# A change to a kernel

A Trainium2 kernel in raw Bass. Each change is traced through the code before it is run; then its result is given, and at the end why.

## The inputs

The reference program's inputs, by name, type and shape:

~~~text
x: float32 [8, 512, 256]
ctx_1024: float32 [8, 1601, 256]
L0_xattn_Wq: float32 [256, 256]
L0_xattn_bq: float32 [256]
L0_xattn_Wk: float32 [256, 256]
L0_xattn_bk: float32 [256]
L0_xattn_Wv: float32 [256, 256]
L0_xattn_bv: float32 [256]
L0_xattn_Wo: float32 [256, 256]
L0_xattn_bo: float32 [256]
L0_ffn_w_gate: float32 [704, 256]
L0_ffn_w_up: float32 [704, 256]
L0_ffn_w_down: float32 [256, 704]
~~~

## The kernel

This version passes the check below. Parts that the changes do not touch are left out, as marked.

~~~python
import concourse.bass as bass
from concourse import mybir
from contextlib import ExitStack
F32 = mybir.dt.float32
BF16 = mybir.dt.bfloat16
I32 = mybir.dt.int32
ALU = mybir.AluOpType
ACT = mybir.ActivationFunctionType
AX = mybir.AxisListType
B, S, E, T, H, D = 8, 512, 256, 1601, 16, 16
I = 704
NC2 = E // 128
QT = S // 128
# ... lines 14 to 18 left out
TP = 1602
# ... lines 20 to 22 left out
NB = 16
NF = (I + 127) // 128
FW = [128] * (I // 128) + ([I % 128] if I % 128 else [])
IH = I // 2
WP = 88
WT = I // WP
K_PARTS = [0, 0, 0, 1, 1, 2]
Q_PARTS = [0, 1, 2, 0, 1, 0]
NBLK = len(K_PARTS)
MAXROW = NBLK * D
# ... lines 33 to 49 left out
G_SPLITS = NC2 + len(CW)
def ring_jobs(mine):
    jobs = []
    for name, key in (x[:2] for x in PE_ORDER):
        for n, width in ((("gate", 2), ("up", 2)) if name == "gu" else ((name, 1),)):
            if n not in ("r", "pv", "pvT") and mine(n, key):
                jobs.append((n, key, width, "F" if n in ("attT", "o", "xqT", "gate", "up") else "P"))
    return jobs
def vector_takes(name, key):
    return name in ("o", "up")
A_JOBS = ring_jobs(lambda name, key: not vector_takes(name, key))
D_JOBS = ring_jobs(vector_takes)
class Ring:
    def __init__(self, jobs):
        self.index = {(n, k): i for i, (n, k, _, _) in enumerate(jobs)}
        self.kind = [f for _, _, _, f in jobs]
        self.banks, at = [], 0
# ... lines 67 to 70 left out
    def runs(self, it, i):
        return it.kind == "loop" or self.kind[i] == ("P" if it.kind == "first" else "F")
    def value(self, it, count):
        ran = sum(self.runs(it, i) for i in range(count))
        return ran if it.kind == "first" else it.b(self.n, self.n_p - self.n + ran)
    def done(self, it, name, key):
        return self.value(it, self.index[(name, key)] + 1)
# ... lines 78 to 83 left out
A = Ring(A_JOBS)
DR = Ring(D_JOBS)
class Iteration:
    def __init__(self, kind, i, ahead):
        self.kind, self.i, self.ahead = kind, i, ahead
# ... lines 89 to 92 left out
    def f(self, per, k):
        return self.b(per, k - per)
# ... lines 95 to 100 left out
FFN_FRONT = {0: [("max", 0)], 1: [("scales", 0)], 2: [("max", 1)], 3: [("scales", 1)], 4: [("power", 0)], 5: [("magic", 0)],
             16: [("power", 2)], 17: [("magic", 2)], 23: [("power", 3)], 24: [("magic", 3)]}
FFN_BACK = {8: [("power", 1), ("magic", 1)], 12: [("max", 2), ("scales", 2)], 21: [("max", 3), ("scales", 3)]}
# ... lines 104 to 109 left out
    before, stream = stream[:n0], stream[n0:]
# ... lines 111 to 125 left out
def ffn_jobs(n):
    jobs = []
    for t, at in enumerate(HQT_AT):
# ... lines 129 to 135 left out
R_SEQ = {"first": EARLY_ALL + R_BEFORE + [x for s in R_STEPS for x in s],
         "loop": [x for n in range(G_LAST - 1, STEPS) for x in [PVT_2] * (n == G_LAST + 1) + EARLY.get(n, [])]
         + R_BEFORE[:5] + [PVT_LAST] + R_BEFORE[5:] + [x for n, s in enumerate(R_STEPS) for x in s + ffn_jobs(n)],
         "last": [PVT_2, PVT_LAST] + [x for t in range(QT) for x in HQT[t] + [("down", t, 0)]]}
IN_FRONT = {"first": len(EARLY_ALL), "loop": len(EARLY_ALL) + 1, "last": 1}
class RRing:
    def __init__(self):
        self.index = {k: {x: i for i, x in enumerate(seq)} for k, seq in R_SEQ.items()}
        self.shift = {"first": 0, "loop": len(R_SEQ["first"]) % 3, "last": len(R_SEQ["first"]) % 3}
        assert len(R_SEQ["loop"]) % 3 == 0
        for k in ("first", "loop"):
# ... lines 147 to 149 left out
    def value(self, it, ran, jobs=lambda x: True):
        n = {k: sum(map(jobs, seq)) for k, seq in R_SEQ.items()}
        return ran if it.kind == "first" else it.b(n["loop"], n["first"] - n["loop"] + ran)
# ... lines 153 to 165 left out
def xattn_ffn(nc, x, ctx_in, wqT, wkT, wvT, woT, bq, bk, bv, bo, w_gate, w_up, w_down, out, scr_k, scr_q):
    es = ExitStack()
    with es:
# ... lines 169 to 172 left out
        def sem(name):
            return es.enter_context(nc.semaphore(name))
        ident = sb("ident", [128, 128])
        wq, wk, wv, wo = (sb(n, [128, NC2, E]) for n in ("wq", "wk", "wv", "wo"))
        one = sb("one", [128, 1])
        bqk, bvc = sb("bqk", [128, 2, NC2]), sb("bvc", [128, NC2])
        bvl, bob = sb("bvl", [128, NC2, 128]), sb("bob", [128, E])
        wguT = sb("wguT", [128, NC2, 2 * I])
# ... lines 181 to 183 left out
        ctxT = sb("ctxT", [128, NC2 * TP])
        cT = ctxT[:, :].rearrange("p (c n) -> p c n", c=NC2)
        kparts = sb("kparts", [128, 3 * TP], BF16)
        kp = kparts[:, :].rearrange("p (a n) -> p a n", a=3)
        qp = sb("qp", [128, NC2, 3, S], BF16)
        kstack = sb("kstack", [MAXROW + 3, H, TP], BF16)
        qstack = sb("qstack", [MAXROW + 3, H, S], BF16)
# ... lines 191 to 195 left out
        attTr = reg[:, 3216:3216 + NC2 * S].rearrange("p (c n) -> p c n", c=NC2)
        hqT = cin[:, 0:NF * 128].rearrange("p (f n) -> p f n", f=NF)
        mt = [cin[:, NF * 128 + I * j:NF * 128 + I * (j + 1)] for j in range(2)]
        kx = [(hb if j < 4 else reg)[:, 402 * j:402 * j + 401] for j in range(8)]
        ht = [hb[:, I * j:I * (j + 1)] for j in range(3)] + [cin[:, NF * 128 + 2 * I:NF * 128 + 3 * I]]
# ... lines 201 to 208 left out
        rowsT = sb("rowsT", [128, NC2, S])
# ... lines 210 to 213 left out
        ah, sh, rh = (sb(n, [128, QT, I // NB]) for n in ("ah", "sh", "rh"))
# ... lines 215 to 220 left out
        wraw = [ctxT[0:WP, 0:WT * E], kparts[0:WP, 0:2 * WT * E].bitcast(F32),
                qp[:, :, :, :].rearrange("p m a n -> p (m a n)")[:, 0:2 * NC2 * I].bitcast(F32)]
        wtmp = cin[:, 0:WT * E]
        st = ps("st", [128, 4, S])
        rb = ps("rb", [128, 3, S])
        pvb = ps("pvb", [128, S])
        s_const, s_ones, s_w, s_wraw, s_ctx, s_x = (sem(n) for n in ("s_const", "s_ones", "s_w", "s_wraw", "s_ctx", "s_x"))
        a_full, a_free, d_full, d_free = (sem(n) for n in ("a_full", "a_free", "d_full", "d_free"))
        r_full, r_free, ra_free = sem("r_full"), sem("r_free"), sem("ra_free")
        st_full, exp_done, pv_done, pvs_done = (sem(n) for n in ("st_full", "exp_done", "pv_done", "pvs_done"))
        v_link, vf_link, w_link, g_link = (sem(n) for n in ("v_link", "vf_link", "w_link", "g_link"))
        xn_ready, xb_ready, xq_ready = (sem(n) for n in ("xn_ready", "xb_ready", "xq_ready"))
        split_v, split_g = sem("split_v"), sem("split_g")
        k_scr = [sem("k_scr0"), sem("k_scr1"), sem("k_scr2")]
        q_scr, q_stack = sem("q_scr"), [sem("q_stack0"), sem("q_stack1"), sem("q_stack_rest")]
# ... lines 236 to 242 stand in the diff
        bvl_ready, bo_full, bo_ready = sem("bvl_ready"), sem("bo_full"), sem("bo_ready")
        s_out = sem("s_out")
        def need(eng, s, value):
            if not isinstance(value, int) or value > 0:
                eng.wait_ge(s, value)
        def iterations(eng, body):
            body(Iteration("first", 0, 0))
            with eng.Fori(0, B - 1) as i:
                body(Iteration("loop", i, 1))
            body(Iteration("last", 0, B))
        def ctx_piece(j, src):
            w = sum(KROWS[2 * j:2 * j + 2])
            return cT[:, :, KOFF[2 * j]:KOFF[2 * j] + w], src.rearrange("p (c n) -> p c n", c=NC2)[:, :, 0:w]
        WJOBS = [("gu", u, c, half) for u in range(2) for c in range(NC2) for half in range(2)] \
# ... lines 257 to 260 left out
        def _(sp):
            def loads(it):
                bi = it.i + it.ahead
                n0 = 2 * KROWS[0]
                sp.dma_start(xin[:, :, :], x[bi, :, :].rearrange("(t p) n -> p t n", p=128)).then_inc(s_x, 16)
                sp.dma_start(ctx_rows[0:KROWS[0], 0:2, :], ctx_in[bi, 0:n0, :].rearrange("(t p) n -> p t n", t=2)).then_inc(s_ctx, 16)
                sp.dma_start(ctx_rows[0:KROWS[2], 2:NKT, :], ctx_in[bi, n0:T, :].rearrange("(t p) n -> p t n", t=NKT - 2)).then_inc(s_ctx, 16)
            def body(it):
                def maxima_in(g, per=it.b):
                    sp.wait_ge(nmp_ready, per(NG, g + 1))
                    for a in range(3):
                        dst = qstack[MAXROW + a:MAXROW + a + 1, HG * g:HG * (g + 1), :]
                        sp.dma_start(dst, nmp[:, g % 2, a, :]).then_inc(nm_row[g], 16)
                if it.kind != "last":
                    if it.kind != "first":
                        sp.wait_ge(wq_done, 3)
                    loads(it)
                    if it.kind == "first":
                        for dst, src in ((bqk[:, 0, :], bq), (bqk[:, 1, :], bk), (bvc, bv)):
                            for c in range(NC2):
                                sp.dma_start(dst[:, c:c + 1], src[c * 128:(c + 1) * 128].rearrange("(p o) -> p o", o=1)).then_inc(s_w, 16)
                        for dst, src in ((wq, wqT), (wk, wkT), (wv, wvT), (wo, woT)):
                            sp.dma_start(dst[:, :, :], src.rearrange("(c p) n -> p c n", p=128)).then_inc(s_w, 16)
                        sp.dma_start(bob[:, :], bo.rearrange("(o n) -> o n", o=1).broadcast_to([128, E])).then_inc(s_w, 16)
                    def parts_out(m, p0, p1, n0, n1, s):
                        sp.dma_start(scr_k[m * 128 + p0:m * 128 + p1, :, n0:n1], kp[p0:p1, :, n0:n1]).then_inc(s, 16)
                    def q_out(m):
                        sp.wait_ge(split_g, it.b(G_SPLITS, m + 1))
                        sp.dma_start(scr_q[m * 128:(m + 1) * 128, :, :], qp[:, m, :, :]).then_inc(q_scr, 16)
                        sp.wait_ge(q_scr, it.b(32, 16 * (m + 1)))
                    def stack_in(g):
                        src = scr_k.rearrange("(h i) a n -> i h a n", i=D)
                        for blk, a in enumerate(K_PARTS):
                            sp.dma_start(kstack[blk * D:(blk + 1) * D, HG * g:HG * (g + 1), 0:T],
                                         src[:, HG * g:HG * (g + 1), a, :]).then_inc(k_stack[g], 16)
                    def q_in(h0, h1, s):
                        for blk, a in enumerate(Q_PARTS):
                            sp.dma_start(qstack[blk * D:(blk + 1) * D, h0:h1, :],
                                         scr_q.rearrange("(h i) a n -> i h a n", i=D)[:, h0:h1, a, :]).then_inc(s, 16)
                    if it.kind != "first":
                        maxima_in(NG - 1, it.f)
                    q_out(0)
                    q_in(0, HG, q_stack[0])
                    for n, w in enumerate(CW):
                        sp.wait_ge(split_v, it.b(4, n + 1))
                        parts_out(0, 0, HG * D, COFF[n], COFF[n] + w, k_scr[0])
                    sp.wait_ge(k_scr[0], it.b(64, 64))
                    stack_in(0)
                    parts_out(0, HG * D, 128, 0, T, k_scr[1])
                    q_out(1)
                    q_in(HG, 2 * HG, q_stack[1])
                    sp.wait_ge(k_scr[1], it.b(16, 16))
                    stack_in(1)
                    sp.wait_ge(split_g, it.b(G_SPLITS, G_SPLITS))
                    parts_out(1, 0, 128, 0, T, k_scr[2])
                    sp.wait_ge(k_scr[2], it.b(16, 16))
# ... lines 317 to 327 stand in the diff
                if it.kind == "last":
                    maxima_in(NG - 1, it.f)
# ... lines 330 to 335 stand in the diff
            sp.wait_ge(s_out, B * QT * 16)
        @block.tensor
        def _(pe):
            mm = nc.tensor.matmul
            def body(it):
                def a_begin(name, key):
                    need(pe, a_free, A.free(it, name, key))
                    return [st[:, n, :] for n in A.banks[A.index[(name, key)]]]
                def d_begin(name, key):
                    need(pe, d_free, DR.free(it, name, key))
                    return [st[:, 2 + n, :] for n in DR.banks[DR.index[(name, key)]]]
                def rows_T(bank, c, rows):
                    for t in range(QT):
                        last = nc.tensor.transpose(bank[:, t * 128:(t + 1) * 128], rows[:, t, c * 128:(c + 1) * 128], ident[:, :])
                    return last
                def transposed(name, c, rows):
                    bank, = a_begin(name, c)
                    rows_T(bank, c, rows).then_inc(a_full, 1)
# ... lines 354 to 361 left out
                def o(p):
                    if p == 0:
                        pe.wait_ge(a_free, A.done(it, "attT", 1))
                    bank, = d_begin("o", p)
                    for t in range(2):
                        rows = slice((2 * p + t) * 128, (2 * p + t + 1) * 128)
                        for c in range(NC2):
                            last = mm(bank[:, t * E:(t + 1) * E], attTr[:, c, rows], wo[:, c, :], start=(t == 0 and c == 0), stop=(c == NC2 - 1), skip_group_check=True)
                    last.then_inc(d_full, 1)
                def early(kind, j, o):
# ... lines 372 to 375 left out
                    if kind == "ctxT":
                        if j == 0:
                            pe.wait_ge(s_ctx, it.b(32, 32))
                        for kt in range(2 * j, min(2 * j + 2, NKT)):
                            for c in range(NC2):
# ... lines 381 to 384 left out
                    if kind == "q":
                        if j == 0:
                            if it.kind == "first":
                                pe.wait_ge(s_w, 11 * 16)
                            pe.wait_ge(r_free, RR.taken(it, ("xnT", 1, 0)))
                        for c in range(NC2):
                            last = mm(o, wq[:, c, j * 128:(j + 1) * 128], rowsT[:, c, :], start=(c == 0), stop=(c == NC2 - 1))
# ... lines 392 to 396 left out
                def k_piece(m, n, bank):
                    w = CW[n]
                    for c in range(NC2):
                        last = mm(bank[:, 0:w], wk[:, c, m * 128:(m + 1) * 128], cT[:, c, COFF[n]:COFF[n] + w], start=(c == 0), stop=(c == NC2 - 1))
                    return last
                def k(n):
                    bank, = a_begin("k", n)
                    k_piece(1, n, bank).then_inc(a_full, 1)
                def v_rows(j):
# ... lines 406 to 408 left out
                    for kt in range(2 * j, min(2 * j + 2, NKT)):
                        w = KROWS[kt]
                        for c in range(NC2):
                            last = mm(bank[0:w, (kt % 2) * E:(kt % 2 + 1) * E], cT[:, c, KOFF[kt]:KOFF[kt] + w], wv[:, c, :],
                                      start=(kt % 2 == 0 and c == 0), stop=(c == NC2 - 1), skip_group_check=True)
                    last.then_inc(a_full, 1)
                def gate_up(t, fill):
                    if t == 0:
                        pe.wait_ge(a_free, A.done(it, "xqT", 1))
                    n = 0
                    for name, ring_begin, full, first in (("gate", a_begin, a_full, 0), ("up", d_begin, d_full, I)):
                        banks = ring_begin(name, t)
                        for half in range(2):
                            for c in range(NC2):
                                last = mm(banks[half][:, 0:IH], rowsT[:, c, t * 128:(t + 1) * 128],
                                          wguT[:, c, first + half * IH:first + (half + 1) * IH], start=(c == 0), stop=(c == NC2 - 1))
                                if half == 1 and c == 1:
                                    last.then_inc(full, 1)
                                fill(GU_R[t][n])
                                n += 1
                def r_job(job):
# ... lines 430 to 433 left out
                    elif it.kind != "first":
                        pe.wait_ge(r_free, RR.value(it, prior, lambda x: x[0] != "hqT"))
                    o = rb[:, RR.bank(it, job), :]
                    if kind in ("xnT", "ctxT", "q", "k"):
                        last = early(kind, g, o)
                    elif kind == "max":
                        u, n2 = divmod(j, len(CW))
                        hd, t = HG * g + u // QT, u % QT
                        if j == 0:
                            pe.wait_ge(k_stack[g], it.b(NBLK * 16, NBLK * 16))
                            if g < 3:
                                pe.wait_ge(q_stack[g], it.b(NBLK * 16, NBLK * 16))
                        last = mm(o[:, 0:CW[n2]], qstack[0:MAXROW, hd, t * 128:(t + 1) * 128],
                                  kstack[0:MAXROW, hd, COFF[n2]:COFF[n2] + CW[n2]], start=True, stop=True)
                    elif kind == "nm":
# ... lines 449 to 455 stand in the diff
                    elif kind == "down":
                        pe.wait_ge(ra_free, RR.taken(it, ("hqT", g, 1)))
                        for f in range(NF):
                            last = mm(o[:, 0:E], hqT[0:FW[f], f, :], wdT[0:FW[f], f, :], start=(f == 0), stop=(f == NF - 1))
                    else:
                        pe.wait_ge(pvs_done, it.f(NG, g + 1) if g >= NG - 2 else it.b(NG, g + 1))
                        for t in range(QT):
                            last = nc.tensor.transpose(o[:, t * 128:(t + 1) * 128], pvs[:, t * 128:(t + 1) * 128], ident[:, :])
                    last.then_inc(r_full, 1)
                def scores(n, pair, per):
                    g, kt = divmod(n, NKT)
                    job = 2 * n + pair
                    if n == 0:
                        need(pe, a_free, A.all_done(it))
                        need(pe, d_free, DR.all_done(it))
# ... lines 471 to 474 left out
                    for h in range(2):
                        hd = HG * g + 2 * pair + h
                        last = mm(st[0:KROWS[kt], 2 * pair + h, :], kstack[:, hd, KOFF[kt]:KOFF[kt] + KROWS[kt]], qstack[:, hd, :], start=True, stop=True)
                    last.then_inc(st_full, 1)
                def weighted(n, per):
# ... lines 480 to 483 left out
                    if n == 0:
                        pe.wait_ge(a_free, A.done(it, "v", 6))
# ... lines 486 to 500 left out
                if it.kind == "first":
                    pe.wait_ge(s_const, 1)
# ... lines 503 to 505 left out
                    for c in range(NC2):
                        last = mm(st[:, 0, 0:E], bvl[:, c, :], wo[:, c, :], start=(c == 0), stop=(c == NC2 - 1))
                    last.then_inc(bo_full, 1)
                    pe.wait_ge(bo_ready, 1)
                else:
                    for job in EARLY[G_LAST - 1] if it.kind == "loop" else []:
                        r_job(job)
                    for n in range(G_LAST, STEPS):
                        jobs = [PVT_2] if n == G_LAST + 1 else []
                        step(n, it.f, jobs + (EARLY.get(n, []) if it.kind == "loop" else []))
                    pe.wait_ge(exp_done, it.b(2 * STEPS, -1))
                todo = list(R_BEFORE if it.kind != "last" else [])
                def fill(n):
                    for _ in range(min(n, len(todo))):
                        r_job(todo.pop(0))
                steps_p = {"k": k, "v": v_rows}
                steps_f = {"attT": attT, "o": o, "xqT": xqT, "gu": lambda t: gate_up(t, fill)}
                for item in PE_ORDER:
                    if item == PVT_LAST:
                        if it.kind != "first":
                            r_job(item)
                    elif item[0] == "pv":
# ... lines 528 to 542 stand in the diff
                else:
                    for n in range(G_LAST):
                        step(n, it.b, R_STEPS[n])
                        if it.kind == "loop":
                            for job in ffn_jobs(n):
                                r_job(job)
                if it.kind == "first":
                    pe.wait_ge(exp_done, 2 * G_LAST)
                    pe.wait_ge(wq_done, 3)
                    for n, (kind, u, c, half) in enumerate(WJOBS):
                        o = st[:, n % 4, :]
                        need(pe, wt_free, n - 3)
                        if kind == "gu":
                            for k in range(WT // 2):
                                t = half * (WT // 2) + k
                                last = nc.tensor.transpose(o[:, k * WP:(k + 1) * WP], wraw[u][:, t * E + c * 128:t * E + (c + 1) * 128], ident[0:WP, 0:WP])
                        else:
                            for k in range(2):
                                f = 2 * u + k
                                for t in range(NC2):
                                    last = nc.tensor.transpose(o[0:FW[f], k * E + t * 128:k * E + (t + 1) * 128],
                                                               wraw[2][:, t * I + f * 128:t * I + f * 128 + FW[f]], ident[:, :])
# ... lines 565 to 568 left out
        def _(act):
            def body(it):
                def a_take(name, key):
                    act.wait_ge(a_full, A.done(it, name, key))
                    return [st[:, n, :] for n in A.banks[A.index[(name, key)]]]
                def take_output(g):
                    if g == NG - 2:
                        act.wait_ge(r_full, RR.value(it, 0))
                    elif g:
                        act.wait_ge(r_full, RR.full(it, ("pvT", g - 1, 0)))
                    elif it.kind != "first":
# ... lines 580 to 601 left out
                def silu(t):
                    a_take("gate", t)
                    nc.scalar.activation(ht[t].rearrange("p (h n) -> p h n", h=2), st[:, 0:2, 0:IH], ACT.Silu).then_inc(a_free, 1)
# ... lines 605 to 623 left out
                if it.kind == "first":
# ... lines 625 to 631 left out
                for name, key in [x[:2] for x in PE_ORDER]:
                    if name == "pv" and it.kind != "first":
                        take_output(NG - 1)
                    name = "gate" if name == "gu" else name
                    if (name, key) in A.index and A.runs(it, A.index[(name, key)]):
# ... lines 637 to 640 left out
                if it.kind != "last":
                    act.wait_ge(split_g, it.b(G_SPLITS, G_SPLITS))
                    for n in range(G_LAST):
# ... lines 644 to 646 left out
                        if it.kind == "loop" and n in HQT_AT:
                            hqT_take(HQT_AT.index(n))
                if it.kind == "first":
                    for n, (kind, u, c, half) in enumerate(WJOBS):
                        act.wait_ge(wt_full, n + 1)
                        src = st[:, n % 4, :]
                        if kind == "gu":
                            nc.scalar.copy(wguT[:, c, u * I + half * IH:u * I + (half + 1) * IH], src[:, 0:IH]).then_inc(wt_free, 1)
                        elif 2 * u + 1 < NF - 1:
                            nc.scalar.copy(wdT[:, 2 * u:2 * u + 2, :], src.rearrange("p (k n) -> p k n", k=2)).then_inc(wt_free, 1)
                        else:
                            nc.scalar.copy(wdT[:, 2 * u, :], src[:, 0:E])
                            nc.scalar.copy(wdT[0:FW[-1], 2 * u + 1, :], src[0:FW[-1], E:2 * E]).then_inc(wt_free, 1)
            iterations(act, body)
# ... lines 661 to 667 stand in the diff
                count = {"v": 0, "f": 0, "w": 0}
                def link(ins, which="v"):
                    count[which] += 1
                    s, value = {"v": (v_link, lambda n: it.b(LINKS_V, n)), "f": (vf_link, lambda n: it.f(LINKS_VF, n)),
                                "w": (w_link, lambda n: n)}[which]
                    ins.then_inc(s, 1)
                    dve.wait_ge(s, value(count[which]))
                def row_norm(src, dst, which):
                    for t in range(QT):
                        last = v.bn_stats(st6[:, t, :], src[:, t, :])
                    link(last, which)
                    v.memset(tmp4[:, 0:1], 0.0)
                    for t in range(QT):
                        last = v.bn_aggr(mv[:, t, :], st6[:, t, :])
# ... lines 682 to 694 left out
                def scales(amax, sc, rc, which):
# ... lines 696 to 702 left out
                def power(vals, m, which):
                    link(v.tensor_scalar(m.bitcast(I32), vals.bitcast(I32), EXPONENT, None, ALU.bitwise_and), which)
                def magic(m):
                    return v.tensor_scalar(m, m, 1.0, ROUND, ALU.max, ALU.mult)
                def quantize(vals, m, amax, sc, rc, which, between=lambda: None):
                    n = vals.shape[-1] // NB
                    block_max(vals, amax, which)
                    link(scales(amax, sc, rc, which), which)
                    between()
                    link(v.tensor_tensor(blocks(vals), blocks(vals), over(rc, n), ALU.mult), which)
                    between()
                    power(vals, m, which)
                    link(magic(m), which)
                    between()
                    link(v.tensor_tensor(vals, vals, m, ALU.add), which)
                    between()
                    link(v.tensor_tensor(vals, vals, m, ALU.subtract), which)
                    between()
                    return v.tensor_tensor(blocks(vals), blocks(vals), over(sc, n), ALU.mult)
                def d_take(name, key):
                    dve.wait_ge(d_full, DR.done(it, name, key))
                    return [st[:, 2 + n, :] for n in DR.banks[DR.index[(name, key)]]]
# ... lines 725 to 728 left out
                def r_job(job):
# ... lines 730 to 734 left out
                    elif kind == "ctxT":
                        v.tensor_copy(*ctx_piece(g, src)).then_inc(r_free, 1)
                    elif kind == "q":
                        if g == 0:
                            if it.kind == "first":
# ... lines 740 to 743 left out
                    elif kind == "k":
# ... lines 745 to 752 left out
                    elif kind == "max":
# ... lines 754 to 758 left out
                    elif kind == "nm":
# ... lines 760 to 770 left out
                    elif kind == "down":
                        v.tensor_tensor(x1[:, g, :], x1[:, g, :], src[:, 0:E], ALU.add).then_inc(r_free, 1)
                    else:
# ... lines 774 to 776 left out
                        elif g or it.kind != "first":
# ... lines 778 to 783 left out
                    row_norm(xin, xq3, "v").then_inc(xn_ready, 1)
                for job in R_SEQ[it.kind][:IN_FRONT[it.kind]]:
                    r_job(job)
                todo = list(R_BEFORE if it.kind != "last" else [])
                def take_r(n=1):
                    for _ in range(min(n, len(todo))):
                        r_job(todo.pop(0))
                def residual(p):
                    if p == 0:
                        dve.wait_ge(xb_ready, it.f(1, 1))
                        if it.kind == "loop":
                            dve.wait_ge(split_g, it.b(G_SPLITS, NC2))
                    src, = d_take("o", p)
                    v.tensor_tensor(x1[:, 2 * p:2 * p + 2, :], src.rearrange("p (t n) -> p t n", t=2), xb[:, 2 * p:2 * p + 2, :], ALU.add).then_inc(d_free, 1)
# ... lines 798 to 804 stand in the diff
                        take_r(key)
                    elif name == "pvT" and it.kind != "first":
                        r_job(item)
                    elif name == "o" and it.kind != "first":
                        residual(key)
                    elif name == "norm" and it.kind != "first":
                        dve.wait_ge(d_free, DR.done(it, "o", 1))
                        link(row_norm(x1, xq3, "f"), "f")
                for item in DVE_ORDER:
                    step(item)
                between = list(DVE_BETWEEN)
                if it.kind != "first":
                    quantize(xq[:, :], mx2, ax[:, :], sx[:, :], rx[:, :], "f", lambda: between and step(between.pop(0))).then_inc(xq_ready, 1)
                for item in between:
                    step(item)
                def h_tile(t):
                    dve.wait_ge(a_free, A.done(it, "gate", t))
                    d_take("up", t)
                    h = ht[t]
                    v.tensor_tensor(h.rearrange("p (h n) -> p h n", h=2), h.rearrange("p (h n) -> p h n", h=2), st[:, 2:4, 0:IH], ALU.mult).then_inc(d_free, 1)
                def ffn_steps(steps):
                    for what, t in steps:
                        if what == "max":
                            dve.wait_ge(d_free, DR.done(it, "up", t))
                            block_max(ht[t], ah[:, t, :], "f")
# ... lines 830 to 838 stand in the diff
                if it.kind != "first":
                    h_at = {R_PRE + sum(map(sum, GU_R[:t + 1])) + H_LAG: t for t in range(QT)} if it.kind == "loop" else {}
                    tiles = 0
                    for n in range(len(R_BEFORE) if it.kind == "loop" else 0):
                        if n in h_at:
                            h_tile(h_at[n])
# ... lines 845 to 851 stand in the diff
                    def weight_scales(u):
                        w, p = wraw[u], (WP, WP, 128)[u]
                        k = w.shape[-1] // NB
                        dve.wait_ge(s_wraw, 48)
                        block_max(w, aw[0:p, u, 0:k], "w")
                        scales(aw[0:p, u, 0:k], sw[0:p, u, 0:k], rw[0:p, u, 0:k], "w").then_inc(ws_ready, 1)
                    def weight_powers(u):
                        w, p = wraw[u], (WP, WP, 128)[u]
                        dve.wait_ge(wy_ready, u + 1)
                        if u:
                            dve.wait_ge(wq_done, u)
                        power(w, wtmp[0:p, 0:w.shape[-1]], "w")
                        magic(wtmp[0:p, 0:w.shape[-1]]).then_inc(wm_ready, 1)
                    weight_steps = {5: (weight_scales, 0), 6: (weight_scales, 1), 7: (weight_scales, 2),
                                    10: (weight_powers, 0), 18: (weight_powers, 1), 26: (weight_powers, 2)}
                    for n in range(G_LAST):
                        if it.kind == "first" and n in weight_steps:
                            step, u = weight_steps[n]
                            step(u)
                        if it.kind == "loop":
                            ffn_steps(FFN_FRONT.get(n, []))
                        for job in R_STEPS[n]:
                            r_job(job)
                        if it.kind == "loop":
                            ffn_steps(FFN_BACK.get(n, []))
                            for job in ffn_jobs(n):
                                if job[0] == "down":
                                    r_job(job)
                    if it.kind == "loop":
# ... lines 881 to 893 stand in the diff
        def _(pool):
            g_ = nc.gpsimd
            g_.memset(ident[:, :], 0.0).then_inc(g_link, 1)
            g_.memset(one[:, :], 1.0).then_inc(g_link, 1)
# ... lines 898 to 905 stand in the diff
            def body(it):
                if it.kind != "last":
                    def x_bias():
                        pool.wait_ge(s_x, it.b(16, 16))
                        if it.kind != "first":
                            pool.wait_ge(d_free, DR.done(it, "o", 1))
                        else:
                            pool.wait_ge(bo_ready, 1)
                        g_.tensor_tensor(xb[:, :, :], xin[:, :, :], bob[:, :].unsqueeze(1).to_broadcast([128, QT, E]), ALU.add).then_inc(xb_ready, 1)
                    work = [(m, qx[m], qp[:, m, :, :]) for m in range(NC2)] \
                        + [(n, kx[4 + n][:, 0:w], kp[:, :, COFF[n]:COFF[n] + w]) for n, w in enumerate(CW)]
                    for n, (key, full, parts) in enumerate(work):
                        if n == NC2:
                            x_bias()
                        if n < NC2:
                            pool.wait_ge(r_free, RR.taken(it, ("q", key, 0)))
                        else:
                            pool.wait_ge(a_free, A.done(it, "k", key))
                        g_.tensor_tensor(full, full, parts[:, 0, :], ALU.subtract).then_inc(rest, 1)
                        pool.wait_ge(rest, it.b(2 * G_SPLITS, 2 * n + 1))
                        g_.tensor_tensor(parts[:, 1, :], full, one[:, 0:1].to_broadcast([128, full.shape[-1]]), ALU.mult).then_inc(rest, 1)
                        pool.wait_ge(rest, it.b(2 * G_SPLITS, 2 * n + 2))
                        g_.tensor_tensor(parts[:, 2, :], full, parts[:, 1, :], ALU.subtract).then_inc(split_g, 1)
                if it.kind == "first":
                    def wblocks(ap):
                        return ap.rearrange("p (a c) -> p a c", c=NB)
                    for u in range(3):
                        w, p = wraw[u], (WP, WP, 128)[u]
                        k = w.shape[-1] // NB
                        pool.wait_ge(ws_ready, u + 1)
                        g_.tensor_tensor(wblocks(w), wblocks(w), rw[0:p, u, 0:k].unsqueeze(2).to_broadcast([p, k, NB]), ALU.mult).then_inc(wy_ready, 1)
                        pool.wait_ge(wm_ready, u + 1)
                        m = wtmp[0:p, 0:w.shape[-1]]
                        g_.tensor_tensor(w, w, m, ALU.add).then_inc(w_step, 1)
                        pool.wait_ge(w_step, 2 * u + 1)
                        g_.tensor_tensor(w, w, m, ALU.subtract).then_inc(w_step, 1)
                        pool.wait_ge(w_step, 2 * u + 2)
                        g_.tensor_tensor(wblocks(w), wblocks(w), sw[0:p, u, 0:k].unsqueeze(2).to_broadcast([p, k, NB]), ALU.mult).then_inc(wq_done, 1)
                if it.kind != "first":
                    def blocks(ap):
# ... lines 946 to 965 stand in the diff
        ("w_gate", "L0_ffn_w_gate"), ("w_up", "L0_ffn_w_up"), ("w_down", "L0_ffn_w_down")]
def kernel(**inputs):
    import numpy as _np
    import concourse.bacc as _bacc
    from concourse import mybir as _mybir
    from concourse.bass_utils import run_bass_kernel_spmd as _run
    nc = _bacc.Bacc("TRN2", target_bir_lowering=False, num_devices=1)
    arrays, args = {}, []
    for name, key in _INS:
        a = _np.asarray(inputs[key])
        a = _np.ascontiguousarray(a.T if name in ("wqT", "wkT", "wvT", "woT") else a)
        arrays[name] = a
        args.append(nc.dram_tensor(name, a.shape, _mybir.dt.from_np(a.dtype), kind="ExternalInput").ap())
# ... lines 979 to 984 left out
~~~

## The check

Each version is built for the chip and then run in the instruction-level simulator with its race detector on. The run must end, and the outputs must be finite and agree with the reference within bounds. A version can fail by a data race, a semaphore race, a deadlock, NaN or inf, wrong values, a read of memory that it has not written, or a refusal by the build. The simulator fills memory that was never written with NaN and refuses most reads of bytes that still belong to an earlier tile. The race detector takes semaphore waits and drains, with what follows from them, as order. Queue order serves between TensorE's matmuls and transposes, except in the row-tile case below; on another engine it does not order a compute instruction's write after an earlier compute instruction's read, whatever the distance. It also counts as data races, when nothing orders them, two engines on one PSUM bank and 32-partition quadrant, reads included; two matmuls from different row tiles of one tiling mode into one bank and quadrant; and two Pool instructions in which different Q7 cores both read or both write the same 16 partitions, the cores being counted from each operand's start partition. A wait on an engine's compute instruction covers its earlier compute instructions. Most reads of SBUF or PSUM bytes last written under another tensor's name are refused, padding included.

## Change 1, to the kernel above

~~~diff
--- before.py
+++ after.py
@@ -236,7 +236,7 @@
         k_stack = [sem(f"k_stack{g}") for g in range(NG)]
         nm_row = [sem(f"nm_row{g}") for g in range(NG)]
         nmx_ready, nmp_ready = sem("nmx_ready"), sem("nmp_ready")
-        h_ready, y_ready, m_ready, hq_ready = (sem(n) for n in ("h_ready", "y_ready", "m_ready", "hq_ready"))
+        h_ready, y_ready, m_ready, hq_ready, hq_v = (sem(n) for n in ("h_ready", "y_ready", "m_ready", "hq_ready", "hq_v"))
         ws_ready, wy_ready, wm_ready, w_step = (sem(n) for n in ("ws_ready", "wy_ready", "wm_ready", "w_step"))
         wq_done, wt_full, wt_free = (sem(n) for n in ("wq_done", "wt_full", "wt_free"))
         rest, q_step = sem("rest"), sem("q_step")
@@ -317,11 +317,11 @@
                     q_in(2 * HG, H, q_stack[2])
                     stack_in(2)
                     stack_in(3)
-                    if it.kind == "first":
-                        sp.wait_ge(a_full, A.done(it, "v", 6))
-                        for u, src in enumerate((w_gate, w_up)):
-                            sp.dma_start(wraw[u].rearrange("p (t n) -> p t n", t=WT), src.rearrange("(t p) n -> p t n", p=WP)).then_inc(s_wraw, 16)
-                        sp.dma_start(wraw[2].rearrange("p (t n) -> p t n", t=NC2), w_down.rearrange("(t p) n -> p t n", p=128)).then_inc(s_wraw, 16)
+                def weights_in():
+                    sp.wait_ge(a_full, A.done(it, "v", 6))
+                    for u, src in enumerate((w_gate, w_up)):
+                        sp.dma_start(wraw[u].rearrange("p (t n) -> p t n", t=WT), src.rearrange("(t p) n -> p t n", p=WP)).then_inc(s_wraw, 16)
+                    sp.dma_start(wraw[2].rearrange("p (t n) -> p t n", t=NC2), w_down.rearrange("(t p) n -> p t n", p=128)).then_inc(s_wraw, 16)
                 def rows_out(t):
                     sp.wait_ge(r_free, RR.taken(it, ("down", t, 0)))
                     sp.dma_start(out[it.i + (it.ahead - 1), t * 128:(t + 1) * 128, :], x1[:, t, :]).then_inc(s_out, 16)
@@ -330,6 +330,8 @@
                 for what, n in (("max", 0), ("max", 1), ("rows", 0), ("rows", 1), ("max", 2), ("rows", 2), ("rows", 3)):
                     if what == "max" and it.kind != "last":
                         maxima_in(n)
+                        if it.kind == "first" and n == 0:
+                            weights_in()
                     elif what == "rows" and it.kind != "first":
                         rows_out(n)
             iterations(sp, body)
@@ -449,7 +451,9 @@
                         pe.wait_ge(nmx_ready, it.b(NG, g + 1))
                         last = nc.tensor.transpose(o[0:HG * QT, 0:128], nmx[:, g % 2, :], ident[:, :])
                     elif kind == "hqT":
-                        if j == 0:
+                        if j == 0 and it.kind == "last":
+                            pe.wait_ge(hq_v if g % 2 else hq_ready, g // 2 + 1 if g % 2 else it.f(QT, g // 2 + 1))
+                        elif j == 0:
                             pe.wait_ge(hq_ready, it.f(QT, g + 1))
                         for n, f in enumerate(range(4 * j, min(4 * j + 4, NF))):
                             last = nc.tensor.transpose(o[0:FW[f], n * 128:(n + 1) * 128], ht[g][:, f * 128:f * 128 + FW[f]], ident[:, :])
@@ -528,15 +532,19 @@
                         if it.kind != "first":
                             weighted(STEPS - 1, it.f)
                     elif item[0] == "r":
-                        fill(item[1])
+                        if it.kind == "loop":
+                            fill(item[1])
                     elif item[0] in steps_p:
                         if it.kind != "last":
                             steps_p[item[0]](item[1])
+                        if it.kind == "first":
+                            fill(3)
                     elif it.kind != "first":
                         steps_f[item[0]](item[1])
                 fill(len(todo))
                 if it.kind == "first":
-                    pe.wait_ge(s_ones, 3)
+                    pe.wait_ge(s_ones, 2)
+                    pe.wait_ge(g_link, 3)
                 if it.kind == "last":
                     for job in R_SEQ["last"][2:]:
                         r_job(job)
@@ -661,7 +669,6 @@
         @block.vector
         def _(dve):
             v = nc.vector
-            v.memset(kstack[MAXROW:MAXROW + 3, :, :].bitcast(F32), 1.0 + 2.0 ** -23 * 0x3F80).then_inc(s_ones, 1)
             v.memset(vv[:, :, :, D:D + 1], 1.0).then_inc(s_ones, 1)
             v.memset(pvb[:, :], 0.0).then_inc(s_ones, 1)
             def body(it):
@@ -798,7 +805,6 @@
                 if it.kind == "first":
                     dve.wait_ge(bo_full, 1)
                     v.tensor_tensor(bob[:, :], bob[:, :], st[:, 0, 0:E], ALU.add).then_inc(bo_ready, 1)
-                    dve.wait_ge(s_ones, 3)
                 def step(item):
                     name, key = item[:2] if item else (None, None)
                     if name == "r":
@@ -830,9 +836,10 @@
                         elif what == "scales":
                             scales(ah[:, t, :], sh[:, t, :], rh[:, t, :], "f").then_inc(h_ready, 1)
                         elif what == "power":
-                            dve.wait_ge(y_ready, it.f(QT, t + 1))
+                            made = t if it.kind == "loop" else t // 2
+                            dve.wait_ge(y_ready, it.f(QT, made + 1))
                             if t >= 2:
-                                dve.wait_ge(hq_ready, it.f(QT, t - 1))
+                                dve.wait_ge(hq_ready, it.f(QT, t - 1 if it.kind == "loop" else made))
                             power(ht[t], mt[t % 2], "f")
                         else:
                             magic(mt[t % 2]).then_inc(m_ready, 1)
@@ -845,7 +852,7 @@
                             tiles += 1
                         if n >= len(R_BEFORE) - len(todo):
                             take_r()
-                    for t in range(tiles, QT):
+                    for t in range(tiles, QT) if it.kind == "loop" else ():
                         h_tile(t)
                 take_r(len(todo))
                 if it.kind != "last":
@@ -881,13 +888,21 @@
                         dve.wait_ge(s_out, it.f(QT * 16, QT * 16))
                     assert count["v"] == LINKS_V, count
                 else:
-                    for t in range(QT):
-                        ffn_steps([("max", t), ("scales", t)])
-                    for t in range(QT):
-                        ffn_steps([("power", t), ("magic", t)])
+                    def whole(t):
+                        quantize(ht[t], mt[t % 2], ah[:, t, :], sh[:, t, :], rh[:, t, :], "f").then_inc(hq_v, 1)
+                    for t in (0, 1):
+                        h_tile(2 * t)
+                        ffn_steps([("max", 2 * t), ("scales", 2 * t)])
+                        h_tile(2 * t + 1)
+                        if t == 0:
+                            ffn_steps([("power", 0), ("magic", 0)])
+                            whole(1)
+                    ffn_steps([("power", 2), ("magic", 2)])
+                    dve.wait_ge(d_free, DR.done(it, "up", 3))
+                    whole(3)
                     for t in range(QT):
                         r_job(("down", t, 0))
-                if it.kind != "first":
+                if it.kind == "loop":
                     assert count["f"] == LINKS_VF, count
             iterations(dve, body)
         @block.gpsimd
@@ -898,8 +913,10 @@
             pool.wait_ge(g_link, 2)
             g_.affine_select(out=ident[:, :], in_=ident[:, :], compare_op=ALU.not_equal, fill=1.0, base=0,
                              pattern=[[-1, 128]], channel_multiplier=1).then_inc(s_const, 1)
+            pool.wait_ge(s_const, 1)
+            g_.memset(kstack[MAXROW:MAXROW + 3, :, :].bitcast(F32), 1.0 + 2.0 ** -23 * 0x3F80).then_inc(g_link, 1)
             pool.wait_ge(s_w, 11 * 16)
-            pool.wait_ge(g_link, 2)
+            pool.wait_ge(g_link, 3)
             for c in range(NC2):
                 last = g_.tensor_copy(bvl[:, c, :], bvc[:, c:c + 1].to_broadcast([128, 128]))
             last.then_inc(bvl_ready, 1)
@@ -946,20 +963,20 @@
                         return ap.rearrange("p (a c) -> p a c", c=NB)
                     def over(sc):
                         return sc.unsqueeze(2).to_broadcast([128, I // NB, NB])
-                    def scaled(t):
-                        pool.wait_ge(h_ready, it.f(QT, t + 1))
+                    def scaled(t, n):
+                        pool.wait_ge(h_ready, it.f(QT, n + 1))
                         g_.tensor_tensor(blocks(ht[t]), blocks(ht[t]), over(rh[:, t, :]), ALU.mult).then_inc(y_ready, 1)
-                    def rounded(t):
+                    def rounded(t, n):
                         y, m = ht[t], mt[t % 2]
-                        pool.wait_ge(m_ready, it.f(QT, t + 1))
+                        pool.wait_ge(m_ready, it.f(QT, n + 1))
                         g_.tensor_tensor(y, y, m, ALU.add).then_inc(q_step, 1)
-                        pool.wait_ge(q_step, it.f(2 * QT, 2 * t + 1))
+                        pool.wait_ge(q_step, it.f(2 * QT, 2 * n + 1))
                         g_.tensor_tensor(y, y, m, ALU.subtract).then_inc(q_step, 1)
-                        pool.wait_ge(q_step, it.f(2 * QT, 2 * t + 2))
+                        pool.wait_ge(q_step, it.f(2 * QT, 2 * n + 2))
                         g_.tensor_tensor(blocks(y), blocks(y), over(sh[:, t, :]), ALU.mult).then_inc(hq_ready, 1)
-                    for t in range(QT):
-                        scaled(t)
-                        rounded(t)
+                    for n, t in enumerate(range(QT) if it.kind == "loop" else (0, 2)):
+                        scaled(t, n)
+                        rounded(t, n)
             iterations(pool, body)
 _INS = [("x", "x"), ("ctx_in", "ctx_1024"), ("wqT", "L0_xattn_Wq"), ("wkT", "L0_xattn_Wk"), ("wvT", "L0_xattn_Wv"), ("woT", "L0_xattn_Wo"),
         ("bq", "L0_xattn_bq"), ("bk", "L0_xattn_bk"), ("bv", "L0_xattn_bv"), ("bo", "L0_xattn_bo"),
~~~

### Trace

1. Hunks in order.
- Semaphore `hq_v` is added.
- SP: the three weight DMAs become `weights_in()`, called in "first" after `maxima_in(0)`.
- PE hqT: in "last", odd tiles wait on `hq_v` and even ones on `hq_ready`.
- PE: "r" items fill only in "loop"; "first" does `fill(3)` after each k/v item. The ones wait becomes `s_ones` 2 plus `g_link` 3.
- DVE: the kstack memset and the later `s_ones` 3 wait go.
- DVE "power": new `made` counts. `h_tile` is deferred in "last". The last FFN uses `whole(1)` and `whole(3)`. The assert is limited to loop.
- Pool: kstack memset with waits; `scaled`/`rounded` take `(t, n)`, with tiles 0, 2 in "last".

2. Kstack memset on Pool. MAXROW = 6*16 = 96, so it writes SBUF partitions 96..98. 1.0 + 0x3F80*2^-23 has bits 0x3F803F80, a bf16 1.0 pair, and a row of 16*1602 bf16 is an even count. GpSimd may write SBUF. Does a different Q7 core collide? Counted from start partition 96, core 0 writes 96..111, while `affine_select` on ident has core 6 write those. The Trainium skill's GPSIMD page says consecutive Pool instructions are no barrier between cores. `pool.wait_ge(s_const, 1)` puts the memset after `affine_select`, itself after `g_link` 2 covering both earlier memsets. `pool.wait_ge(g_link, 3)` stands before the bvl copies. Both neighbours are ordered.

3. Readers of rows 96..98. "max" jobs read `kstack[0:MAXROW]` only, and the SP stack DMAs write rows 0..95. `scores` reads all rows. The first `scores` in "first" follows `pe.wait_ge(g_link, 3)`. The third `g_link` increment cannot precede Pool's wait for 2. `s_ones` now has two increments, both DVE, and PE waits 2. No semaphore is ambiguous and none is short.

4. Removed `dve.wait_ge(s_ones, 3)`. What did it order? DVE's memsets of kstack's rows 96..98, vv's ones and pvb. Later pvb users are PE, which waits `s_ones` 2 before its steps, and whoever reads after PE's pv completion. Order through PE remains. Printed DVE code touches neither vv nor pvb again; the DVE lines of the pvT branch are left out.

5. PE order in "first". The first k or v item can now run before any R_BEFORE job. `k(n)` has no printed wait for ctxT. Could `k(0)` read cT before DVE's copies? PE passes `pe.wait_ge(bo_ready, 1)` before PE_ORDER. DVE raises `bo_ready` after `for job in R_SEQ[it.kind][:IN_FRONT[it.kind]]: r_job(job)`, which for "first" is all of EARLY_ALL. If the ctxT copies are in EARLY_ALL, as `IN_FRONT` and `early` indicate, all are older DVE instructions and a wait covers them. Weights: the q job waits `s_w` 176 and 6+4+1 = 11 DMAs exist. That read is ordered.

6. Can `fill(3)` close a cycle? Job order on PE is unchanged: R_BEFORE in sequence. In "first" DVE has no D-ring jobs (o and up are kind F), so it takes R jobs in the same sequence. A max job of group 0 waits on `k_stack[0]` and `q_stack[0]`. SP needs `split_g` 1, from Pool after the q job, and `split_v` 4, from DVE's m=0 k pieces. Neither printed chain includes PE's A items. Conversely, if ACT holds `k` items until SP has moved old kparts (that wait is left out), two A items bring 6 fills before a third starts, enough for four k pieces if these lead R_BEFORE. A third item might wait for a bank, but by then those pieces are issued. The final `fill(len(todo))` issues the rest. SP's `split_g` 6 wait needs ACT's k takes, whose matmuls are in the item loop; a group 0 max does not need that SP point. The ring lines are partly left out, but no cycle shows.

7. `weights_in` after `maxima_in(0)`. Its destinations are ctxT, kparts and qp. Earlier SP waits `split_g` full, `k_scr[2]` and `q_scr` still precede it; `split_g` full covers PE's `k` item reads of ctxT, and `a_full` for v 6 covers its v reads, earlier m=0 pieces included or already consumed for split_v. DVE's first `s_wraw` 48 wait is at n = 5. `maxima_in(0)` needs `nmp_ready` 1, and group 0's maxima rows feed the scores at step 0, so DVE raises it before n = 5. v 6 is issued before the steps. SP then reaches `weights_in` without needing DVE step 5, and `maxima_in(1)` comes after. DVE and SP do not block each other.

8. Last-iteration counts. `f(4,k)` in "last" is 32+k-4 = 28+k; seven loop trips give 28.
- `h_ready`: `ffn_steps` scales for tiles 0, 2 → 29, 30; Pool waits n=0 → 29, n=1 → 30. `quantize` calls `scales` with no such increment.
- `y_ready`: 29, 30; DVE power t=0 waits 29, t=2 has made=1 and waits 30.
- `m_ready`: 29, 30 by the two `magic` steps; `whole` sends its magic to `vf_link`.
- `q_step`: base 56; waits 57, 58, 59, 60 against four increments.
- `hq_ready`: PE g=0 waits 29, g=2 waits 30. `hq_v`: g=1 waits 1, g=3 waits 2.
Every target is met by one engine in order.

9. Same-engine hazards in the new DVE block. Trip t=0: `h_tile(0)`, max 0 waits `d_free` for up 0, scales 0, `h_tile(1)`, power 0, magic 0, `whole(1)`. Does `block_max(ht[1])` read `h_tile(1)`'s output unfenced? power 0 is linked: DVE waits its own later `vf_link` increment, which covers `h_tile(1)`. Trip t=1: `h_tile(2)`, max with its `d_free` wait, scales 2, `h_tile(3)`, power 2, magic 2, then `dve.wait_ge(d_free, DR.done(it, "up", 3))` and `whole(3)`. All fenced.

10. Scratch reuse. mt[1] was last read by Pool for tile 3 of the previous trip. `whole(1)` follows the wait for `y_ready` 29, a later Pool instruction, covering mt[1], sh[:,1] and rh[:,1]. mt[0] for tile 2: `hq_ready` f(4, 1) = 29 means Pool finished tile 0. mt[1] in `whole(3)` follows the linked subtract of `whole(1)`. mt ends at 768+1408 = 2176, where ht[3] starts: disjoint.

11. Shapes and links: ht[t] is [128,704], 704/16 = 44, matching ah, sh, rh [128,44]. The two-SBUF-input ops start in partition 0, so the hang of the Trainium skill's Vector page does not apply. `vf_link` may exceed LINKS_VF in "last", but values run on from the base with no later trip, and the assert there is gone. Loop counts are unchanged.

12. Progress in "last". PE's gate_up of tile 2 needs `d_free` of earlier ups; DVE reaches `h_tile(2)` after power 0, which needs only Pool, which needs only `h_ready`/`m_ready`. DVE's downs come after `whole(3)`; PE's hqT waits depend on no down by DVE beyond ring turns: down 1's bank waits for down 0, while `whole(3)` needs no R job. No cycle.

13. Weighing: no printed fault. The riskiest new access is `whole(1)` reading ht[1] and reusing mt[1], closed by power 0's `vf_link` and `y_ready` waits; next is Pool's kstack memset, closed by the `s_const` and `g_link` 3 waits. Residual risk is in the omitted ACT and ring lines around `fill(3)`. The forecast is a pass.

Verdict before the run: it passes the check (chance of passing: 83 in 100).

### Result

The version passed the check.

## Why change 1 passed

A near version failed with a data race:

~~~text
RaceCondition: Serialization hazard (Pool instruction with Q7 core 6 writing SBUF partitions 96-111 then Pool instruction with Q7 core 0 writing SBUF partitions 96-111): the earlier instruction is Pool instruction #8 and engine Pool is only synchronized with Pool instructions through #6 when the current instruction issues; two Q7 cores both reading, or both writing, the same 16 SBUF partitions at the same time can corrupt data and hang the Pool engine (seen on trn2 hardware). Make the Pool engine wait for the earlier instruction's completion before it issues the current one.
Earlier instruction:
[cut]
~~~

From that version to this one (the hunks that bear on the fault; 6 others are left out):

~~~diff
--- before.py
+++ after.py
@@ -542,5 +544,6 @@
                 fill(len(todo))
                 if it.kind == "first":
-                    pe.wait_ge(s_ones, 3)
+                    pe.wait_ge(s_ones, 2)
+                    pe.wait_ge(g_link, 3)
                 if it.kind == "last":
                     for job in R_SEQ["last"][2:]:
@@ -902,7 +914,8 @@
             g_.affine_select(out=ident[:, :], in_=ident[:, :], compare_op=ALU.not_equal, fill=1.0, base=0,
                              pattern=[[-1, 128]], channel_multiplier=1).then_inc(s_const, 1)
-            g_.memset(kstack[MAXROW:MAXROW + 3, :, :].bitcast(F32), 1.0 + 2.0 ** -23 * 0x3F80).then_inc(s_ones, 1)
+            pool.wait_ge(s_const, 1)
+            g_.memset(kstack[MAXROW:MAXROW + 3, :, :].bitcast(F32), 1.0 + 2.0 ** -23 * 0x3F80).then_inc(g_link, 1)
             pool.wait_ge(s_w, 11 * 16)
-            pool.wait_ge(g_link, 2)
+            pool.wait_ge(g_link, 3)
             for c in range(NC2):
                 last = g_.tensor_copy(bvl[:, c, :], bvc[:, c:c + 1].to_broadcast([128, 128]))
~~~

The easiest place to break is the new Pool memset of `kstack[MAXROW:MAXROW + 3, :, :]`. MAXROW is 6 × 16 = 96, so counting cores from the operand's start makes core 0 write partitions 96-111. The preceding `affine_select` on `ident` starts at partition 0, so its core 6 writes the same 16 partitions.

The deciding rule, stated by the check and the message, is that two Q7 cores may not both write them unordered. The GPSIMD page adds that consecutive Pool instructions are no barrier between cores. `pool.wait_ge(s_const, 1)` makes Pool wait for `affine_select` to complete.

The near version lacked that wait. Its message reports core 6, then core 0, writing 96-111, with Pool synchronized only through #6 while the earlier instruction is #8. The header names no opcodes, but `affine_select` then the memset is the only pair among the printed Pool instructions that fits its core order: no other operand starts at partition 96, and the wait for `g_link` 2 already covers the two earlier memsets.

The memset's increment also moved from `s_ones` to `g_link`, and `pool.wait_ge(g_link, 3)` orders it before the `bvl` copies, where the cores meet in the other order. With the old `g_link` 2 that second pair would stay open (not run separately). PE keeps its guard through `s_ones` 2 and `g_link` 3.

In the last iteration the counts agree: `h_ready`, `y_ready`, `m_ready` and `hq_ready` reach 29 and 30, `q_step` 57 to 60, `hq_v` 1 and 2.

On a chip. No chip run of this version is shown, and a pass in the simulator leaves that open.

The trace in hindsight. Step 2 decided it: it found core 0 of the memset against core 6 of `affine_select`, and closed both sides with `s_const` 1 and `g_link` 3. The near run confirms the first. The recount agrees: 11 DMAs give `s_w` 176, `f(4,k)` is 28+k, the `q_step` base is 56, and `mt` ends at 2176.

Step 4 on pvb users, step 5 on the contents of EARLY_ALL, step 6 on what leads R_BEFORE and on ACT's waits, step 7 on when `nmp_ready` rises and step 12 on bank turns rested partly on left-out lines. The pass settles those doubts for the simulator: no deadlock or race from `fill(3)`, the moved weight loads or the dropped `s_ones` wait.

To carry over. When a Pool instruction is added whose operand starts at a nonzero partition, count the Q7 cores from that start and compare them with the Pool instructions before and after it. Each pair in which different cores both read or both write the same 16 partitions needs a wait that covers the earlier one, or an explicit drain, between them.
